# A change to a kernel

A Trainium2 kernel in raw Bass. Each change is traced through the code before it is run; then its result is given, and at the end why.

## The inputs

From the reference program:

~~~python
kernel_name = 'mk_decoder_preln_d1_seqx_r4_af1ab0'
~~~

The reference program's inputs, by name, type and shape:

~~~text
x: float32 [2, 512, 1024]
ctx_4096: float32 [2, 1024, 1024]
L0_attn_w_qkv: float32 [1536, 1024]
L0_attn_b_qkv: float32 [1536]
L0_attn_w_o: float32 [1024, 1024]
L0_attn_b_o: float32 [1024]
L0_xattn_x1_scale: float32 [1]
L0_xattn_x1_zp: float32 [1]
L0_xattn_x2_scale: float32 [1]
L0_xattn_x2_zp: float32 [1]
L0_ffn_W_org: float32 [1024, 1024]
L0_ffn_lora_down: float32 [8, 1024, 64]
L0_ffn_lora_up: float32 [8, 64, 1024]
L0_ffn_lora_keys: float32 [8, 128]
L0_ffn_Wq: float32 [128, 1024]
~~~

## The kernel

This version passes the check below. Parts that the changes do not touch are left out, as marked.

~~~python
from contextlib import ExitStack
import concourse.bass as bass
from concourse import mybir
F32 = mybir.dt.float32
F32R = mybir.dt.float32r
BF16 = mybir.dt.bfloat16
I32 = mybir.dt.int32
ALU = mybir.AluOpType
ACT = mybir.ActivationFunctionType
AX_X = mybir.AxisListType.X
P = 128
B, S, D = 2, 512, 1024
HD = 32
NH, NKV = 32, 8
GROUP = NH // NKV
NT = S // P
KD = D // P
CHUNKS = NKV // 2
QW = 2 * GROUP * HD
KW = 2 * HD
CW = QW + 2 * KW
NW = 512
NN = D // NW
# ... lines 24 to 26 left out
KCTX = 1024 // P
# ... lines 28 to 32 left out
ROUND = 12582912.0
HALF_RANGE = 128.0
W_SLOTS = 8
STAGE_SLOTS = 4
# ... lines 37 to 40 left out
DMA_LATENCY = 2000
# ... lines 42 to 45 left out
class Program:
# ... lines 47 to 54 left out
    def issue(self, engine, call, after=(), signal=None, by=1, n=NW):
        at = self.clock[engine]
        for token in after:
            if token is None:
                continue
            at = max(at, self.time[token])
            name, value = token
            if self.waited[engine].get(name, 0) < value:
                self.waited[engine][name] = value
                self.queue[engine].append(("wait", name, value))
        self.queue[engine].append(("do", call, signal, by))
        fixed, per_column = COST[engine]
        self.clock[engine] = done = at + fixed + per_column * n
        if engine == "sync":
            self.clock[engine] = at + fixed
            self.dma_clock = max(self.dma_clock, at) + per_column * n
            done = self.dma_clock + DMA_LATENCY
        if signal is None:
            return None
        assert self.owner.setdefault(signal, engine) == engine
        self.value[signal] = self.value.get(signal, 0) + by
        token = signal, self.value[signal]
        self.time[token] = done + SIGNAL[engine]
        return token
# ... lines 79 to 87 left out
def decoder_layer(nc, x, ctx_kv, w_qkv, b_qkv, w_o, b_o, w_org, lora_down, lora_up, keys, w_q,
                  quant, rope, ident, ident_b, mask_b, out):
    prog = Program()
    with ExitStack() as stack:
        def sb(name, shape, dt=F32):
            return stack.enter_context(nc.sbuf_tensor(name, shape, dt))
        def bank(name):
            return stack.enter_context(nc.psum_tensor(name, [P, 512], F32))
        act_t = [sb(f"act_t{i}", [P, 2, KD, S], F32R) for i in range(3)]
        NORM_T, ATTN_T, FFN_T, LORA_T = (0, 2), (1, 0), (1, 0), (2, 1)
        def quantised_t(b, k):
            return act_t[1][:, 0, k, :] if b == 0 else act_t[2][:, k // 4, 4 + k % 4, :]
        xres = sb("xres", [P, NT, D])
        xnorm = sb("xnorm", [P, 2, D])
        w_hi = sb("w_hi", [P, W_SLOTS, NW], F32R)
        w_lo = sb("w_lo", [P, W_SLOTS, NW], F32R)
        stage = sb("stage", [P, STAGE_SLOTS, NW])
# ... lines 105 to 112 stand in the diff
        prob = prob_all[:, 0:P_SLOTS, :]
        prob_t = prob_all[:, P_SLOTS:P_SLOTS + PROBT_SLOTS, :]
        residual = [xres, prob_all[:, 0:NT * D // S, :].rearrange("p (t a) c -> p t (a c)", t=NT)]
        neg_max = sb("neg_max", [P, 2, NT * GROUP])
        row_sum = sb("row_sum", [P, 2, NT * GROUP])
        inv_sum = sb("inv_sum", [P, NT * GROUP])
# ... lines 119 to 133 stand in the diff
        mean_var = sb("mean_var", [P, NT, 2])
        ln_s = sb("ln_s", [P, 4, NT])
        ln_i = sb("ln_i", [P, 2, NT], I32)
        tok_sum = sb("tok_sum", [P, NT, KD])
        mean_t = sb("mean_t", [P, KD])
        mean_r = sb("mean_r", [P, KD, 2], F32R)
        route = sb("route", [P, 2])
        query_w = rope_tmp[:, 0, :]
        soft = sb("soft", [P, 4])
        coef = sb("coef", [P, 2, E])
# ... lines 144 to 148 left out
        misc_bank = bank("misc")
        ready = {}
        issue = prog.issue
        for name in ["misc", "xnorm0", "xnorm1", "bias", "dense0", "dense1", "pv", "inv_wide",
# ... lines 153 to 157 left out
        take = ready.pop
        streams = {}
        single = []
        PRIORITY = {"single": 0, "values": 1, "turn": 2, "heads": 3, "score": 3, "norm": 4, "normed": 4,
                    "invert": 0, "fetch": 5, "start": 6, "bias": 5, "prepare": 5, "dense": 6}
        def add(stream, engines, needs, fn):
            streams.setdefault(stream, []).append((engines, needs, fn))
        def then(engines, needs, fn):
            single.append((engines, needs, fn))
        def order_steps():
            while True:
                best = None
                heads = [(name, steps[0]) for name, steps in streams.items() if steps]
                heads += [("single", step) for step in single]
                for name, step in heads:
                    engines, needs, _ = step
                    if any(k not in ready for k in needs):
                        continue
                    at = max([prog.time.get(ready[k], 0.0) for k in needs] + [0.0])
                    for engine in engines:
                        free = prog.clock[engine]
                        start = max(free, at)
                        if name in ATTENTION and at <= free + SLACK:
                            start = free
                        if engine != "tensor" and len(engines) > 1:
                            start += WORK.get((engine, len(engines)), 0)
                        key = (start, PRIORITY[name])
                        if best is None or key < best[0]:
                            best = (key, name, step, engine)
# ... lines 187 to 197 left out
        def copy(engine, dst, src, after, name, n):
            if engine == "scalar":
                return issue(engine, lambda e: e.activation(dst, src, ACT.Copy), after=after,
                             signal=f"a_{name}", n=n)
            return issue(engine, lambda e: e.tensor_copy(dst, src), after=after,
                         signal=f"{engine[0]}_{name}", n=n)
        def offset(engine, dst, src, after, name, n):
            if engine == "scalar":
                return issue(engine, lambda e: e.activation(dst, src, ACT.Copy, bias=-(ROUND + HALF_RANGE)),
                             after=after, signal=f"a_{name}", n=n)
            return issue(engine, lambda e: e.tensor_scalar(dst, src, -(ROUND + HALF_RANGE), None, ALU.add),
                         after=after, signal=f"v_{name}", n=n / 2)
        def subtract(engine, dst, a, b, after, name, n):
            return issue(engine, lambda e: e.tensor_tensor(dst, a, b, ALU.subtract), after=after,
                         signal=f"{engine[0]}_{name}", n=n)
        def load(dst, src, name):
            ready[name] = issue("sync", lambda e: e.dma_start(dst, src), signal=f"dma_{name}", by=16)
        def load_constants():
            load(rope_sb[:, :, :, :], rope.rearrange("(t p) a j -> p t a j", p=P), "rope")
            load(identb_sb[:, :], ident_b, "identb")
            load(mask_sb[:, :], mask_b, "mask")
            load(keys_sb[:, :], keys, "keys")
            load(quant_sb[:, :], quant.to_broadcast([P, 4]), "quant")
# ... lines 221 to 232 stand in the diff
            p = len(pieces)
            pieces.append((kind, source, width))
            s, slot = p % STAGE_SLOTS, f"w{p % W_SLOTS}"
            raw = stage[:, s, 0:width]
            dst = raw if len(source.shape) == 2 else raw.rearrange("p (a c) -> p a c", a=source.shape[1])
            hi, lo = slot_hi(p, 0, width), slot_lo(p, 0, width)
            def fetch(_):
                ready[("landed", p)] = issue("sync", lambda e: e.dma_start(dst, source), n=width,
                                             after=[take(f"stage{s}")], signal=f"dma_stage{s}", by=16)
            def round_off(engine):
                ready[("hi", p)] = copy(engine, hi, raw, [ready[("landed", p)], take(slot)], "whi", width)
                then(["vector", "gpsimd"], [("hi", p)], rest)
            def rest(engine):
                ready[("piece", p)] = ready[f"stage{s}"] = subtract(
                    engine, lo, raw, hi.bitcast(F32), [ready[("hi", p)], ready[("landed", p)]], "wlo", width)
            def scale_low(_):
                ready[("scaled", p)] = scale_clip_low(raw, 2, width, [ready[("landed", p)], ready["quant_sb"]], "qctx")
                then(["vector"], [("scaled", p)], high_round)
            def high_round(_):
                ready[("rounded", p)] = clip_high_round(raw, width, [ready[("scaled", p)]], "qctx")
                then(["vector", "scalar"], [("rounded", p), slot], centre)
            def centre(engine):
                after = [ready[("rounded", p)], take(slot)]
                ready[("piece", p)] = ready[f"stage{s}"] = offset(engine, hi, raw, after, "qctx", width)
            add("fetch", ["sync"], [f"stage{s}"], fetch)
            if kind == "split":
                add("prepare", ["scalar"], [("landed", p), slot], round_off)
            else:
                add("prepare", ["scalar"], [("landed", p), "quant_sb"], scale_low)
# ... lines 262 to 266 left out
        def scale_clip_low(raw, which, n, after, name):
            return issue("scalar", lambda e: e.activation(
                raw, raw, ACT.Relu, bias=quant_sb[:, which + 1:which + 2], scale=inv_scale[:, which:which + 1]),
                after=after, signal=f"a_{name}", n=n)
        def clip_high_round(raw, n, after, name):
            return issue("vector", lambda e: e.tensor_scalar(raw, raw, 255.0, ROUND, ALU.min, ALU.add),
                         after=after, signal=f"v_{name}", n=n / 2)
        def ln_step(call, after=(), n=1):
            return issue("vector", call, after=after, signal="v_ln", n=n)
        def norm_stats(src, t, key, after):
            ln_step(lambda e: e.bn_stats(stats[:, t % 2, 0, :], src[:, 0:512]),
                    after + [ready.get(("stats_free", t % 2))], 512)
            token = ln_step(lambda e: e.bn_stats(stats[:, t % 2, 1, :], src[:, 512:1024]), (), 512)
            ready[("stats_free", t % 2)] = ready[(key, 0)] = ln_step(
# ... lines 281 to 284 left out
            chain = [lambda e: e.tensor_scalar(ve, var, EPS, None, ALU.add),
                     lambda e: e.tensor_scalar(bits, ve.bitcast(I32), 1, None, ALU.logical_shift_right),
                     lambda e: e.tensor_scalar(guess, bits, -1.0, RSQRT_SEED, ALU.mult, ALU.add),
                     lambda e: e.tensor_scalar(vh, ve, -0.5, None, ALU.mult)]
            for i in range(3):
                g = guess.bitcast(F32) if i == 0 else y
                chain.append(lambda e, g=g: e.scalar_tensor_tensor(tmp, g, vh, g, ALU.mult, ALU.mult))
                chain.append(lambda e, g=g: e.scalar_tensor_tensor(y, tmp, 1.5, g, ALU.add, ALU.mult))
            def link(i):
                def run(_):
                    ready[(key, i + 1)] = ln_step(chain[i], [ready[(key, i)]])
                    if i + 1 < len(chain):
                        link(i + 1)
                    else:
                        ready[key] = ready[(key, i + 1)]
                then(["vector"], [(key, i)], run)
            link(0)
        def norm_apply(src, dst, t, after):
            return ln_step(lambda e: e.tensor_scalar(dst, src, mean_var[:, t, 0:1], ln_s[:, 2, t:t + 1],
                                                     ALU.subtract, ALU.mult), after, D)
        def layer_norm(b, t, needs, key, then_what):
            slot = f"xnorm{t % 2}"
            def measure(_):
                norm_stats(residual[b][:, t, :], t, (key, "root"), [ready[k] for k in needs])
                then(["vector"], [slot, (key, "root")], apply)
            def apply(_):
                ready[key] = norm_apply(residual[b][:, t, :], xnorm[:, t % 2, :], t,
# ... lines 312 to 340 stand in the diff
        tiles_begun = [0]
        def gemm(name, count, kts, width, pids, moving_is_weight, act, needs, finish, finish_needs=lambda n: [],
                 engine="vector", passes=3, sum_first=False,
                 keep_first=False):
            tiles = ([-1] if sum_first else []) + list(range(count))
            for n in tiles:
                turn = tiles_begun[0] % 2
                tiles_begun[0] += 1
                bank, dst = f"dense{turn}", dense_bank[turn]
                for k in range(kts):
                    p = pids[k]
                    if n < 0:
                        pairs = [(ones_r[:, :], slot_hi(p, 0, width))]
# ... lines 354 to 362 left out
                    def multiply(_, n=n, k=k, p=p, pairs=pairs, bank=bank, dst=dst):
                        after = [ready[("piece", p)]] + [ready[x] for x in needs(n, k)]
                        if k == 0:
                            after.append(take(bank))
# ... lines 367 to 374 left out
                        if k == kts - 1:
                            ready[(name, n, "sum")] = token
                            then([engine], [(name, n, "sum")] + finish_needs(n),
                                 lambda _: finish(n, dst, token, bank))
                    add("dense", ["tensor"], [("piece", p)] + list(needs(n, k)) + ([bank] if k == 0 else []),
                        multiply)
        def halves_of(region):
            return lambda t, half: [region[:, part, 4 * half:4 * half + 4, t * P:(t + 1) * P] for part in range(2)]
        def norm_inputs(b):
            for t in range(NT):
                key = ("normed1", b, t)
# ... lines 386 to 391 left out
                for half in range(2):
                    bank, psum = (f"probt{half}", probt_bank[half]) if b == 0 else ("misc", misc_bank)
                    add("normed", ["tensor"], [key, bank], transpose_half(
                        xres[:, t, :], halves_of(act_t[NORM_T[b]]), t, half, [key], 2, bank, psum,
                        ("norm1", b, t, half), ("xres_free", b, t) if half else None))
        def load_x(b, t, free, key, res=xres):
# ... lines 398 to 417 left out
        def project(n):
# ... lines 419 to 428 left out
            def finish(t, src, token, bank):
                dst = qkv[:, buf, t, :]
                done = issue("vector", lambda e: e.tensor_tensor(dst, src[:, 0:CW], bias[:, :], ALU.add),
# ... lines 432 to 436 left out
                def turn_both(_):
                    ready[("qkv", n, t)] = rotate(buf, t, QW, 2, rotate(buf, t, 0, 2 * GROUP, done))
                then(["gpsimd"], [("biased", n, t), "rope"], turn_both)
            src_t = act_t[NORM_T[b]]
            gemm(("project", n), NT, KD, CW, pids, True,
                 lambda t, k, part: src_t[:, part, k, t * P:(t + 1) * P],
                 lambda t, k: [("norm1", b, t, k // 4)] + (slot_read if k == KD - 1 else []), finish,
                 lambda t: [("bias", n)] + slot_read)
        def out_project(b):
            res = residual[b]
            free = [("xres_free", 1, t) for t in range(NT)] if b == 0 else [("pv", groups - 1, NT - 1)]
            for t in range(NT):
                then(["sync"], free, lambda _, t=t: load_x(
                    b, t, [ready[k] for k in free], ("x_again", b, t), res))
            def load_bo(_):
                ready[("bo", b)] = issue("sync", lambda e: e.dma_start(xnorm[:, 0, :], b_o.to_broadcast([P, D])),
                                         after=[take("xnorm0")], signal="dma_bo", by=16, n=D)
                for t in range(NT):
                    then(["gpsimd"], [("bo", b), ("x_again", b, t)], lambda _, t=t: add_bo(t))
            def add_bo(t):
                ready[("x_bias", b, t)] = issue("gpsimd", lambda e: e.tensor_tensor(
                    res[:, t, :], res[:, t, :], xnorm[:, 0, :], ALU.add),
                    after=[ready[("bo", b)], ready[("x_again", b, t)]], signal="g_xbias", n=D)
                if all(("x_bias", b, t) in ready for t in range(NT)):
                    ready["xnorm0"] = ready[("x_bias", b, t)]
            then(["sync"], ["xnorm0"] + free, load_bo)
            src_t = act_t[ATTN_T[b]]
            for nb in range(NN):
                pids = [add_piece("split", w_o[k * P:(k + 1) * P, nb * NW:(nb + 1) * NW], NW)
                        for k in range(KD)]
                def finish(t, src, token, bank, nb=nb):
                    dst = residual[b][:, t, nb * NW:(nb + 1) * NW]
                    ready[("attended", b, t, nb)] = ready[bank] = issue(
                        "vector", lambda e: e.tensor_tensor(dst, src[:, :], dst, ALU.add),
                        after=[token, ready[("x_bias", b, t)]], signal="v_res")
                    if nb == NN - 1:
                        layer_norm(b, t, [("attended", b, t, nb)], ("plain2", b, t), lambda: quantise_tile(b, t))
                gemm(("out", b, nb), NT, KD, NW, pids, True,
                     lambda t, k, part: src_t[:, part, k, t * P:(t + 1) * P],
                     lambda t, k: [("attn", b, k)], finish, lambda t: [("x_bias", b, t)])
        def quantise_tile(b, t):
            tile = xnorm[:, t % 2, :]
            def first(_):
# ... lines 480 to 487 stand in the diff
            dst = halves_of(act_t[FFN_T[b]])
            if which == 2 and b == 1:
                def dst(t, half):
                    return act_t[2][:, half, 4:8, t * P:(t + 1) * P], None
# ... lines 492 to 536 stand in the diff
                        for k in range(KCTX)]
                first, ctx_sum = pids[0], slot_lo(pids[0], 0, NW)
                def finish(t, src, token, bank, nb=nb, first=first, ctx_sum=ctx_sum):
                    if t < 0:
                        ready[("ctx_sum", b, nb)] = ready[bank] = issue("vector", lambda e: e.tensor_scalar(
                            ctx_sum, src[:, :], shift[:, 1:2], None, ALU.mult),
                            after=[token, ready["quant_sb"]], signal="v_cross")
                        return
                    done = issue("vector", lambda e: e.scalar_tensor_tensor(
                        src[:, :], src[:, :], row_corr[:, t:t + 1], ctx_sum, ALU.add, ALU.add),
                        after=[token, ready[("row_corr", b, t)], ready[("ctx_sum", b, nb)]], signal="v_cross")
                    if t == NT - 1:
                        ready[f"w{first % W_SLOTS}"] = done
                    dst = residual[b][:, t, nb * NW:(nb + 1) * NW]
                    ready[("cross", b, t, nb)] = ready[bank] = issue(
                        "vector", lambda e: e.scalar_tensor_tensor(
                            dst, src[:, :], scale12[:, 0:1], dst, ALU.mult, ALU.add),
                        after=[done], signal="v_cross")
                    if nb == NN - 1:
                        layer_norm(b, t, [("cross", b, t, nb)], ("normed3", b, t), lambda: transposes(b, t, 3))
                gemm(("cross", b, nb), NT, KCTX, NW, pids, True,
                     lambda t, k, part: quantised_t(b, k)[:, t * P:(t + 1) * P],
                     lambda t, k: ["ones"] + ([("norm2", b, t, k // 4)] if t >= 0 else []), finish,
                     lambda t, nb=nb: [] if t < 0 else [("row_corr", b, t), ("ctx_sum", b, nb)],
                     passes=1, sum_first=True, keep_first=True)
        def base_product(b):
            src_t = act_t[FFN_T[b]]
            for nb in range(NN):
                pids = [add_piece("split", w_org[k * P:(k + 1) * P, nb * NW:(nb + 1) * NW], NW)
                        for k in range(KD)]
                def finish(t, src, token, bank, nb=nb):
                    dst = residual[b][:, t, nb * NW:(nb + 1) * NW]
                    ready[("base", b, t, nb)] = ready[bank] = issue(
                        "vector", lambda e: e.tensor_tensor(dst, src[:, :], dst, ALU.add),
                        after=[token, ready[("normed3", b, t)]], signal="v_res")
                gemm(("base", b, nb), NT, KD, NW, pids, True,
                     lambda t, k, part: src_t[:, part, k, t * P:(t + 1) * P],
                     lambda t, k: [("norm3", b, t, k // 4)], finish)
        def lora_down_product(b):
            src_t, lora_t = act_t[FFN_T[b]], act_t[LORA_T[b]]
            wq_pieces = [add_piece("split", w_q.rearrange("(k p) c -> p k c", p=P)[:, 4 * j:4 * j + 4, :], NW)
                         for j in range(2)]
            def v(call, after=()):
# ... lines 580 to 586 stand in the diff
                ready[("mean_r", b)] = v(lambda e: e.tensor_tensor(
                    mean_r[:, :, 1], mean_t[:, :], mean_r[:, :, 0].bitcast(F32), ALU.subtract), [t])
            def query(_):
                free = take("misc")
                for k in range(KD):
                    p = wq_pieces[k // 4]
                    a = (k % 4) * P
                    for i, w in enumerate((slot_hi(p, a, a + P), slot_lo(p, a, a + P))):
                        token = issue("tensor", lambda e, k=k, i=i, w=w: e.matmul(
                            misc_bank[:, 0:2], w, mean_r[:, k, :], start=(k == 0 and i == 0),
                            stop=(k == KD - 1 and i == 1)),
                            after=[ready[("mean_r", b)], ready[("piece", p)], free], signal="t_small", n=60)
                    ready[f"w{p % W_SLOTS}"] = token
                ready[("query_sum", b)] = token
                then(["vector"], [("query_sum", b)], spread)
            def spread(_):
                t = v(lambda e: e.tensor_copy(route[:, :], misc_bank[:, 0:2]), [ready[("query_sum", b)]])
                ready["misc"] = t
                t = v(lambda e: e.tensor_scalar(route[:, 0:1], route[:, 0:1], route[:, 1:2], None, ALU.add),
# ... lines 606 to 608 left out
                then(["tensor"], [("query", b), "misc", "keys"], weigh)
            def weigh(_):
                token = issue("tensor", lambda e: e.matmul(misc_bank[:, 0:E], query_w, keys_sb[:, :],
                                                           start=True, stop=True),
                              after=[ready[("query", b)], ready["keys"], take("misc")], signal="t_small", n=60)
                t = v(lambda e: e.tensor_reduce(soft[:, 0:1], misc_bank[:, 0:E], AX_X, ALU.max, negate=True),
                      [token])
                t = v(lambda e: e.tensor_scalar(soft[:, 1:2], soft[:, 0:1], ROUTE_SCALE, None, ALU.mult), [t])
                t = ready["misc"] = issue("scalar", lambda e: e.activation(
                    coef[:, 0, :], misc_bank[:, 0:E], ACT.Exp, bias=soft[:, 1:2], scale=ROUTE_SCALE,
                    accum_out=soft[:, 2:3]), after=[t], signal="a_route", n=1)
                t = v(lambda e: e.reciprocal(soft[:, 3:4], soft[:, 2:3]), [t])
                t = v(lambda e: e.tensor_scalar(coef[:, 1, :], coef[:, 0, :], soft[:, 3:4], None, ALU.mult), [t])
# ... lines 622 to 628 stand in the diff
                hi, lo = lora_t[:, 0, m, :], lora_t[:, 1, m, :]
                c = coef_rows[:, m:m + 1]
                done = ready[("lora_hi", b, m)] = issue(
                    "scalar", lambda e: e.activation(hi, src[:, :], ACT.Copy, scale=c),
                    after=[token, ready[("coef", b)]], signal="a_lora")
                def rest(_):
                    ready[("lora", b, m)] = ready[bank] = issue("vector", lambda e: e.scalar_tensor_tensor(
                        lo, src[:, :], c, hi.bitcast(F32), ALU.mult, ALU.subtract), after=[done], signal="v_lora")
                then(["vector"], [("lora_hi", b, m)], rest)
            gemm(("down", b), KR, KD, ER, pids, False, lambda m, k, part: src_t[:, part, k, :],
                 lambda m, k: [("norm3", b, t, k // 4) for t in range(NT)], finish_down,
                 lambda m: [("coef", b)], "scalar")
        def lora_up_product(b, nb):
# ... lines 642 to 644 left out
            def finish(t, src, token, bank):
                dst = residual[b][:, t, nb * NW:(nb + 1) * NW]
                done = ready[("summed", b, t, nb)] = ready[bank] = issue(
                    "vector", lambda e: e.tensor_tensor(dst, src[:, :], dst, ALU.add),
                    after=[token, ready[("base", b, t, nb)]], signal="v_res")
                def store(_):
                    ready[("stored", b, t, nb)] = issue("sync", lambda e: e.dma_start(
                        out[b, t * P:(t + 1) * P, nb * NW:(nb + 1) * NW], dst),
                        after=[done], signal=f"dma_out{t}_{nb}", by=16)
                then(["sync"], [("summed", b, t, nb)], store)
# ... lines 655 to 657 left out
        def build_heads(gi, i):
            n, gl = divmod(gi, 2)
            buf = n % 2
            def split(name, parts, src, heads, dst, dst_free, key):
                slot = f"{name}_parts{i % 2}"
                shape = [P, heads, 2, HD]
                wide = src.rearrange("p (h d) -> p h d", d=HD).unsqueeze(2).to_broadcast(shape)
                if name == "q":
                    v4 = parts[:, i % 2, 0:heads, :, :].rearrange("p h (two part) d -> p h two part d", part=2)
                    hi, lo = v4[:, :, :, 0, :], v4[:, :, :, 1, :]
# ... lines 668 to 679 stand in the diff
                    then(["tensor"], [(key, "parts"), "misc"] + dst_free, turn)
                def turn(_):
# ... lines 682 to 691 stand in the diff
                    ready[key] = ready["misc"] = copy(
                        engine, dst, misc_bank[:, 0:heads * P].rearrange("p (h c) -> p h c", h=heads),
                        [ready[(key, "turned")]] + [ready[k] for k in dst_free], "heads", heads * P)
                add("heads", ["scalar"], [("qkv", n, i), slot] + dst_free, round_off)
            if gl == 0:
                split("k", k_parts, qkv[:, buf, i, QW:QW + KW], 2, k_t[:, buf, :, i * P:(i + 1) * P],
                      [("exp", gi - 3, NT - 1, GROUP - 1)] if n >= 2 else [], ("k_t", n, i))
            split("q", q_parts, qkv[:, buf, i, gl * P:(gl + 1) * P], GROUP, q_t[:, :, i * P:(i + 1) * P],
                  [("exp", gi - 1, i, GROUP - 1)] if gi else [], ("q_t", gi, i))
        def scores(gi, i, h):
            n, gl = divmod(gi, 2)
            buf, u, length = n % 2, (gi * NT + i) * GROUP + h, (i + 1) * P
            dst, col, s = score_bank[u % 2], i * GROUP + h, u % P_SLOTS
            bank, row = f"score{u % 2}", f"prob{s}"
            summed = [("inv_sum", gi - 2)] if gi >= 2 else []
            def multiply(_):
                issue("tensor", lambda e: e.matmul(dst[:, 0:length], q_t[:, h, i * P:length],
                                                   k_t[:, buf, gl, 0:length], start=True, stop=False),
                      after=[ready[("q_t", gi, i)], ready[("k_t", n, i)], take(bank)], n=length)
                ready[("score", u)] = issue("tensor", lambda e: e.matmul(
                    dst[:, length - P:length], identb_sb[:, :], mask_sb[:, :], start=False, stop=True),
                    after=[ready["identb"], ready["mask"]], signal="t_score", n=P)
                then(["vector"], [("score", u)], maximum)
            def maximum(_):
                ready[("max", u)] = issue("vector", lambda e: e.tensor_reduce(
                    neg_max[:, gi % 2, col:col + 1], dst[:, 0:length], AX_X, ALU.max, negate=True),
                    after=[ready[("score", u)]], signal="v_max", n=length)
                then(["scalar"], [("max", u), row] + summed, exponentials)
            def exponentials(_):
                ready[("exp", gi, i, h)] = ready[bank] = issue("scalar", lambda e: e.activation(
                    prob[:, s, 0:length], dst[:, 0:length], ACT.Exp, bias=neg_max[:, gi % 2, col:col + 1],
                    accum_out=row_sum[:, gi % 2, col:col + 1]),
                    after=[ready[("max", u)], take(row)] + [ready[k] for k in summed], signal="a_exp",
                    n=length + 100)
            add("score", ["tensor"], [("q_t", gi, i), ("k_t", n, i), bank, "identb", "mask"], multiply)
        def turn_probabilities(gi, i, h):
            u = (gi * NT + i) * GROUP + h
# ... lines 729 to 731 left out
            def turn(_):
                free = take(bank)
# ... lines 734 to 746 left out
        def values(gi, i):
# ... lines 748 to 750 left out
            def multiply(_):
                a = QW + KW + gl * HD
                free = [take("pv")] if i == 0 else []
# ... lines 754 to 764 left out
        def normalise(gi):
# ... lines 766 to 768 left out
            def invert(_):
                ready[("inv_sum", gi)] = issue("vector", lambda e: e.reciprocal(inv_sum[:, :], row_sum[:, gi % 2, :]),
                                               after=[ready[last], ready.get(("wide", gi - 1))], signal="v_inv", n=16)
                then(["scalar"], [("inv_sum", gi), "inv_wide"], spread)
            def spread(_):
                ready[("wide", gi)] = issue("scalar", lambda e: e.activation(
                    inv_wide[:, :, :, :].rearrange("p i h d -> p (i h) d"),
                    inv_sum[:, :].unsqueeze(2).to_broadcast([P, NT * GROUP, HD]), ACT.Copy),
                    after=[ready[("inv_sum", gi)], take("inv_wide")], signal="a_wide")
                then(["tensor"], [("wide", gi), "misc"], turn)
            def turn(_):
                free = take("misc")
                for i in range(NT):
                    t = issue("tensor", lambda e, i=i: e.transpose(
                        misc_bank[:, i * P:(i + 1) * P],
                        inv_wide[:, i, :, :].rearrange("p h d -> p (h d)"), ident_sb[:, :]),
                        after=[ready[("wide", gi)], free], signal="t_inv" if i == NT - 1 else None, n=2 * P)
                ready[("wide_t", gi)] = t
                then(["scalar"], [("wide_t", gi)], take_out)
            def take_out(_):
                ready[("inv_rows", gi)] = ready["misc"] = issue(
                    "scalar", lambda e: e.activation(attn, misc_bank[:, :], ACT.Copy),
                    after=[ready[("wide_t", gi)]], signal="a_inv")
                then(["vector"], [("inv_rows", gi), ("pv", gi, NT - 1)], multiply)
            def multiply(_):
                ready[("attn_out", gi)] = ready["pv"] = issue(
                    "vector", lambda e: e.tensor_tensor(attn, pv_bank[:, :], attn, ALU.mult),
                    after=[ready[("inv_rows", gi)], ready[("pv", gi, NT - 1)]], signal="v_attn")
                then(["scalar"], [("attn_out", gi)], round_off)
            def round_off(_):
                ready[("attn_hi", gi)] = issue("scalar", lambda e: e.activation(dst[:, 0, g, :], attn, ACT.Copy),
                                               after=[ready[("attn_out", gi)]], signal="a_attn")
                then(["vector", "gpsimd"], [("attn_hi", gi)], rest)
            def rest(engine):
                ready["inv_wide"] = ready[("attn", b, g)] = subtract(
                    engine, dst[:, 1, g, :], attn, dst[:, 0, g, :].bitcast(F32), [ready[("attn_hi", gi)]], "attn", 512)
            add("invert", ["vector"], [last] + [("wide", gi - 1)][:gi], invert)
        groups = B * NKV
        units = [(gi, i, h) for gi in range(groups) for i in range(NT) for h in range(GROUP)]
        for gi in range(groups):
            for i in range(NT):
                build_heads(gi, i)
                for h in range(GROUP):
                    scores(gi, i, h)
                    turn_probabilities(gi, i, h)
# ... lines 814 to 820 stand in the diff
        norm_inputs(0)
        for t in range(NT):
            then(["sync"], [("xres_free", 0, t)], lambda _, t=t: load_x(
                1, t, [ready[("xres_free", 0, t)]], ("x", 1, t)))
        norm_inputs(1)
        for n in range(6):
            project(n)
        out_project(0)
        project(6)
        cross_product(0)
# ... lines 831 to 839 left out
        for nb in range(NN):
            lora_up_product(1, nb)
        order_steps()
        final = [ready[("stored", b, t, nb)] for b in range(B) for t in range(NT) for nb in range(NN)]
# ... lines 844 to 862 left out
def kernel(x, ctx_4096, L0_attn_w_qkv, L0_attn_b_qkv, L0_attn_w_o, L0_attn_b_o, L0_xattn_x1_scale,
# ... lines 864 to 869 left out
    halves = np.concatenate([np.arange(0, HD, 2), np.arange(1, HD, 2)])
# ... lines 871 to 908 left out
~~~

## The check

Each version is built for the chip and then run in the instruction-level simulator with its race detector on. The run must end, and the outputs must be finite and agree with the reference within bounds. A version can fail by a data race, a semaphore race, a deadlock, NaN or inf, wrong values, a read of memory that it has not written, or a refusal by the build. The simulator fills memory that was never written with NaN and refuses most reads of bytes that still belong to an earlier tile. The race detector takes semaphore waits and drains, with what follows from them, as order. Queue order serves between TensorE's matmuls and transposes, except in the row-tile case below; on another engine it does not order a compute instruction's write after an earlier compute instruction's read, whatever the distance. It also counts as data races, when nothing orders them, two engines on one PSUM bank and 32-partition quadrant, reads included; two matmuls from different row tiles of one tiling mode into one bank and quadrant; and two Pool instructions in which different Q7 cores both read or both write the same 16 partitions, the cores being counted from each operand's start partition. A wait on an engine's compute instruction covers its earlier compute instructions. Most reads of SBUF or PSUM bytes last written under another tensor's name are refused, padding included.

## Change 1, to the kernel above

~~~diff
--- before.py
+++ after.py
@@ -105,8 +105,8 @@
         qkv = sb("qkv", [P, 2, NT, CW])
         bias = sb("bias", [P, CW])
         rope_tmp = sb("rope_tmp", [P, 4, QW // 2])
-        q_parts = sb("q_parts", [P, 2, GROUP, 4, HD])
-        k_parts = sb("k_parts", [P, 2, 2, 4, HD])
+        q_parts = sb("q_parts", [P, 2, GROUP, 4, HD], F32R)
+        k_parts = sb("k_parts", [P, 2, 2, 4, HD], F32R)
         q_t = sb("q_t", [P, GROUP, S], F32R)
         k_t = sb("k_t", [P, 2, 2, S], F32R)
         prob_all = sb("prob_all", [P, P_SLOTS + PROBT_SLOTS, S])
@@ -119,15 +119,16 @@
         inv_wide = sb("inv_wide", [P, NT, GROUP, HD])
         attn = inv_wide[:, :, :, :].rearrange("p i h d -> p (i h d)")
         rope_sb = sb("rope_sb", [P, NT, 4, HD // 2])
-        ident_sb = sb("ident_sb", [P, P])
+        ident_r = sb("ident_r", [P, P], F32R)
+        ident_sb = ident_r[:, :].bitcast(F32)
         identb_sb = sb("identb_sb", [P, P], BF16)
         mask_sb = sb("mask_sb", [P, P], BF16)
-        ones = sb("ones", [P, 1])
         ones_r = sb("ones_r", [P, P], F32R)
         keys_sb = sb("keys_sb", [P, E])
         quant_sb = sb("quant_sb", [P, 4])
         inv_scale = sb("inv_scale", [P, 4])
         shift = sb("shift", [P, 4])
+        shift_sum = sb("shift_sum", [P, 1])
         scale12 = sb("scale12", [P, 1])
         row_corr = sb("row_corr", [P, NT])
         stats = sb("stats", [P, 2, 2, 6])
@@ -221,12 +222,13 @@
             def work_out(_):
                 def const(call, after=()):
                     return issue("vector", call, after=after, signal="v_const", n=1)
-                const(lambda e: e.memset(ones[:, :], 1.0))
                 ready["ones"] = const(lambda e: e.memset(ones_r[:, :].bitcast(F32), 1.0))
                 const(lambda e: e.reciprocal(inv_scale[:, :], quant_sb[:, :]), [ready["quant"]])
                 const(lambda e: e.tensor_tensor(scale12[:, :], quant_sb[:, 0:1], quant_sb[:, 2:3], ALU.mult))
+                t = const(lambda e: e.tensor_scalar(
+                    shift[:, :], quant_sb[:, :], -1.0, HALF_RANGE, ALU.mult, ALU.add))
                 ready["quant_sb"] = const(lambda e: e.tensor_scalar(
-                    shift[:, :], quant_sb[:, :], -1.0, HALF_RANGE, ALU.mult, ALU.add))
+                    shift_sum[:, :], shift[:, 1:2], float(KCTX * P), None, ALU.mult), [t])
             then(["vector"], ["quant"], work_out)
         pieces = []
         def add_piece(kind, source, width):
@@ -312,29 +314,33 @@
                                         [take(slot), ready[(key, "root")]])
                 then_what()
             then(["vector"], needs, measure)
-        def transpose_half(src_tile, dst, t, half, needs, parts, bank, psum, done_key, read_key=None):
-            src = psum[:, :].rearrange("p (k c) -> p k c", k=4)
+        def transpose_half(src_tile, dst, t, half, needs, parts, bank, psum, done_key, read_key=None,
+                           sums=None):
+            wide = psum[:, :] if parts == 2 else psum[:, :].bitcast(BF16)[:, 0:4 * P]
+            unit = ident_sb if parts == 2 else identb_sb[:, :]
+            src = wide.rearrange("p (k c) -> p k c", k=4)
             hi, lo = dst(t, half)
             def turn(_):
-                after = [ready[k] for k in needs] + [take(bank), ready["ident"]]
+                after = [ready[k] for k in needs] + [take(bank), ready["ident" if parts == 2 else "identb"]]
                 for j in range(4):
                     k = 4 * half + j
                     token = issue("tensor", lambda e, j=j, k=k: e.transpose(
-                        psum[:, j * P:(j + 1) * P], src_tile[:, k * P:(k + 1) * P], ident_sb[:, :]),
-                        after=after, signal="t_xt" if j == 3 else None, n=P * 2)
+                        wide[:, j * P:(j + 1) * P], src_tile[:, k * P:(k + 1) * P], unit), after=after, signal="t_xt" if j == 3 else None, n=P * parts)
                 ready[(done_key, "turned")] = token
                 if read_key:
                     ready[read_key] = token
                 then(["scalar"], [(done_key, "turned")], evacuate)
             def evacuate(engine):
-                take_out = copy if parts == 2 else offset
-                done = take_out(engine, hi, src, [ready[(done_key, "turned")]], "xt", 512)
+                done = copy(engine, hi, src, [ready[(done_key, "turned")]], "xt", 512)
                 if parts == 1:
                     ready[done_key] = ready[bank] = done
                 else:
                     ready[(done_key, "hi")] = done
                     then(["vector"], [(done_key, "hi")], rest)
             def rest(engine):
+                if sums:
+                    ready[(done_key, "sums")] = issue("vector", lambda e: e.tensor_reduce(sums[0], src, AX_X, ALU.add),
+                                                      after=[ready[(done_key, "hi")], sums[1]], signal="v_small")
                 ready[done_key] = ready[bank] = subtract(engine, lo, src, hi.bitcast(F32),
                                                          [ready[(done_key, "hi")]], "xt", 512)
             return turn
@@ -480,8 +486,20 @@
                 ready[("scaled2", b, t)] = scale_clip_low(tile, 0, D, [ready[("plain2", b, t)], ready["quant_sb"]], "qx")
                 then(["vector"], [("scaled2", b, t)], second)
             def second(_):
-                ready[("normed2", b, t)] = clip_high_round(tile, D, [ready[("scaled2", b, t)]], "qx")
+                ready[("rounded2", b, t)] = clip_high_round(tile, D, [ready[("scaled2", b, t)]], "qx")
+                then(["scalar"], [("rounded2", b, t)], third)
+            def third(_):
+                ready[("normed2", b, t)] = issue("scalar", lambda e: e.activation(
+                    tile.bitcast(BF16)[:, 0:D], tile, ACT.Copy, bias=-(ROUND + HALF_RANGE),
+                    accum_out=row_corr[:, t:t + 1]),
+                    after=[ready[("rounded2", b, t)], ready.get(("cross", b - 1, t, NN - 1))],
+                    signal="a_qx", n=D)
+                then(["vector"], [("normed2", b, t)], correct)
                 transposes(b, t, 2)
+            def correct(_):
+                ready[("row_corr", b, t)] = issue("vector", lambda e: e.tensor_scalar(
+                    row_corr[:, t:t + 1], row_corr[:, t:t + 1], shift_sum[:, 0:1], shift[:, 3:4],
+                    ALU.add, ALU.mult), after=[ready[("normed2", b, t)]], signal="v_small", n=1)
             then(["scalar"], [("plain2", b, t)], first)
         def transposes(b, t, which):
             tile, slot = xnorm[:, t % 2, :], f"xnorm{t % 2}"
@@ -492,45 +510,11 @@
             normed = (f"normed{which}", b, t)
             for half in range(2):
                 bank, psum = ("misc", misc_bank) if b == 0 else (f"probt{half}", probt_bank[half])
-                then(["tensor"], [normed, bank], transpose_half(
-                    tile, dst, t, half, [normed], 1 if which == 2 else 2, bank, psum,
-                    (f"norm{which}", b, t, half), (slot + "_read", half) if which == 3 or half == 0 else slot))
-            def quantised_sums(_):
-                free = take("misc")
-                for k in range(KD):
-                    token = issue("tensor", lambda e, k=k: e.matmul(
-                        misc_bank[:, 0:2], quantised_t(b, k)[:, t * P:(t + 1) * P], ones_r[:, 0:2],
-                        start=(k == 0), stop=(k == KD - 1)),
-                        after=[ready[("norm2", b, t, half)] for half in range(2)] + [free, ready["ones"]],
-                        signal="t_small" if k == KD - 1 else None, n=60)
-                ready[("row_sum2", b, t)] = token
-                then(["vector"], [("row_sum2", b, t)], correct)
-            def correct(_):
-                a = issue("vector", lambda e: e.tensor_scalar(
-                    row_corr[:, t:t + 1], shift[:, 1:2], float(KCTX * P), None, ALU.mult),
-                    after=[ready["quant_sb"], ready.get(("cross", b - 1, t, NN - 1))], signal="v_small", n=1)
-                a = issue("vector", lambda e: e.tensor_tensor(
-                    row_corr[:, t:t + 1], misc_bank[:, 0:1], row_corr[:, t:t + 1], ALU.add),
-                    after=[ready[("row_sum2", b, t)], a], signal="v_small", n=1)
-                ready["misc"] = a
-                ready[("row_corr", b, t)] = issue("vector", lambda e: e.tensor_tensor(
-                    row_corr[:, t:t + 1], row_corr[:, t:t + 1], shift[:, 3:4], ALU.mult),
-                    after=[a], signal="v_small", n=1)
-            def token_sums(_):
-                free = take("misc")
-                for k in range(KD):
-                    token = issue("tensor", lambda e, k=k: e.matmul(
-                        misc_bank[:, k:k + 1], tile[:, k * P:(k + 1) * P], ones[:, 0:1],
-                        start=True, stop=True), after=[ready[normed], free],
-                        signal="t_small" if k == KD - 1 else None, n=60)
-                ready[slot] = ready[("sums3", b, t)] = token
-                then(["vector"], [("sums3", b, t)], take_sums)
-            def take_sums(_):
-                ready[("tok_sum", b, t)] = ready["misc"] = issue("vector", lambda e: e.tensor_copy(
-                    tok_sum[:, t, :], misc_bank[:, 0:KD]),
-                    after=[ready[("sums3", b, t)], ready.get(("mean", b - 1))], signal="v_small", n=1)
-            halves = [(f"norm{which}", b, t, half) for half in range(2)]
-            then(["tensor"], halves + ["misc", "ones"], quantised_sums if which == 2 else token_sums)
+                sums = (tok_sum[:, t, 4 * half:4 * half + 4], ready.get(("mean", b - 1))) if which == 3 else None
+                needs = [normed, bank] + ([(f"norm{which}", b, t, 0, "turned")] if half else [])
+                then(["tensor"], needs, transpose_half(
+                    tile if which == 3 else tile.bitcast(BF16), dst, t, half, [normed], 1 if which == 2 else 2, bank, psum,
+                    (f"norm{which}", b, t, half), slot if half else (f"norm{which}", b, t, 0, "turned"), sums))
         def cross_product(b):
             for nb in range(NN):
                 pids = [add_piece("quantise", ctx_kv[b, k * P:(k + 1) * P, nb * NW:(nb + 1) * NW], NW)
@@ -580,7 +564,7 @@
                 return issue("vector", call, after=after, signal="v_route", n=1)
             def mean(_):
                 t = v(lambda e: e.tensor_reduce(mean_t[:, :], tok_sum[:, :, :].rearrange("p t k -> p k t"),
-                                                AX_X, ALU.add), [ready[("tok_sum", b, t)] for t in range(NT)])
+                                                AX_X, ALU.add), [ready[("norm3", b, t, 1)] for t in range(NT)])
                 t = v(lambda e: e.tensor_scalar(mean_t[:, :], mean_t[:, :], 1.0 / S, None, ALU.mult), [t])
                 ready[("mean", b)] = t
                 t = v(lambda e: e.tensor_copy(mean_r[:, :, 0], mean_t[:, :]), [t])
@@ -622,7 +606,7 @@
                 pairs = coef[:, 1, :].rearrange("p (m two) -> p m two", two=2)
                 v(lambda e: e.tensor_copy(coef_rows[0:RANK, :], pairs[0:RANK, :, 0]), [t])
                 ready[("coef", b)] = v(lambda e: e.tensor_copy(coef_rows[RANK:P, :], pairs[RANK:P, :, 1]))
-            add("dense", ["vector"], [("tok_sum", b, t) for t in range(NT)] + [("qkv", B * CHUNKS - 1, NT - 1)], mean)
+            add("dense", ["vector"], [("norm3", b, t, 1) for t in range(NT)] + [("qkv", B * CHUNKS - 1, NT - 1)], mean)
             add("dense", ["tensor"], [("mean_r", b), "misc"] + [("piece", p) for p in wq_pieces], query)
             pids = [add_piece("split", lora_down[k * P:(k + 1) * P, :], ER) for k in range(KD)]
             def finish_down(m, src, token, bank):
@@ -668,12 +652,12 @@
                 else:
                     hi, lo = parts[:, i % 2, 0:heads, 0:2, :], parts[:, i % 2, 0:heads, 2:4, :]
                 def round_off(_):
-                    ready[(key, "hi")] = issue("scalar", lambda e: e.activation(hi.bitcast(F32R), wide, ACT.Copy),
+                    ready[(key, "hi")] = issue("scalar", lambda e: e.activation(hi, wide, ACT.Copy),
                                                after=[ready[("qkv", n, i)], take(slot)], signal="a_split",
                                                n=heads * 2 * HD)
                     then(["vector", "gpsimd"], [(key, "hi")], rest)
                 def rest(engine):
-                    ready[(key, "parts")] = subtract(engine, lo.bitcast(F32R), wide, hi, [ready[(key, "hi")]],
+                    ready[(key, "parts")] = subtract(engine, lo, wide, hi.bitcast(F32), [ready[(key, "hi")]],
                                                      "split", heads * 2 * HD)
                     if name == "q":
                         ready[("q_parts", gi, i)] = ready[(key, "parts")]
@@ -682,10 +666,10 @@
                     free = take("misc")
                     for h in range(heads):
                         token = issue("tensor", lambda e, h=h: e.transpose(
-                            misc_bank[:, h * P:(h + 1) * P],
-                            parts[:, i % 2, h, :, :].rearrange("p a d -> p (a d)"), ident_sb[:, :]),
+                            misc_bank[:, h * P:(h + 1) * P].bitcast(F32R),
+                            parts[:, i % 2, h, :, :].rearrange("p a d -> p (a d)"), ident_r[:, :]),
                             after=[ready[(key, "parts")], free, ready["ident"]],
-                            signal="t_heads" if h == heads - 1 else None, n=2 * P)
+                            signal="t_heads" if h == heads - 1 else None, n=P)
                     ready[slot] = ready[(key, "turned")] = token
                     then(["scalar", "vector"], [(key, "turned")], evacuate)
                 def evacuate(engine):
@@ -814,7 +798,11 @@
                 values(gi, i)
             normalise(gi)
         load_x(0, 0, [], ("x", 0, 0))
-        load(ident_sb[:, :], ident, "ident")
+        load(xnorm[:, 0, 0:P], ident, "raw_ident")
+        def take_ident(engine):
+            ready["ident"] = ready["xnorm0"] = copy(engine, ident_r[:, :], xnorm[:, 0, 0:P],
+                                                    [ready["raw_ident"], take("xnorm0")], "ident", P)
+        then(["scalar"], ["raw_ident"], take_ident)
         for t in range(1, NT):
             add("start", ["sync"], [], lambda _, t=t: load_x(0, t, [], ("x", 0, t)))
         add("start", ["sync"], [], lambda _: load_constants())
~~~

### Trace

1. Hunks in order.
 - `q_parts` and `k_parts` become F32R.
 - `ident_sb` becomes an F32 view of the new `ident_r`. `ones` goes and `shift_sum` [P,1] arrives.
 - `work_out` loses one memset and gains a second step that writes `shift_sum`.
 - `transpose_half` gets a BF16 form for `parts == 1` (banks misc or probt0/1), takes its offset out of the evacuation, and gets an optional `sums` reduce into `tok_sum`.
 - `quantise_tile` gains `third` (in place to BF16, sum into `row_corr`) and a one-instruction `correct`.
 - `transposes` loses the two matmul sum blocks; half 1 now needs half 0 turned and releases the xnorm slot.
 - `mean` waits on `("norm3", b, t, 1)`.
 - Head splitting and turning go to F32R, with output `misc_bank[...].bitcast(F32R)`.
 - `ident` is loaded into `xnorm[:, 0, 0:P]` and copied to `ident_r` by ScalarE.

2. Space and names. `ones` (4 bytes) leaves and `shift_sum` (4 bytes) enters, so there is no growth. `ident_sb` has the same bytes as `ident_r` under one tensor name, so reads through the view meet the name that wrote them. The visible uses of `ident_sb[:, :]` slice an access pattern, which is legal. The printed lines hold no remaining use of `ones`; the key `"ones"` is still set by the `ones_r` memset.

3. Constants. `shift` is written with token `t`, and `shift_sum` is written after `[t]`. `ready["quant_sb"]` is the last of the `v_const` series, so a wait on it covers `inv_scale`, `scale12` and `shift`. The first const that reads `quant_sb` carries `[ready["quant"]]`, and the later ones stand behind that wait on the same queue.

4. Identity. Can a transpose be issued before `ready["ident"]` exists? `norm_inputs` lists needs `[key, bank]` only, while `turn` evaluates `ready["ident"]`. The key used to be set by `load` before `order_steps`; now it is set when `take_ident` is picked. `order_steps` picks the smallest start. `raw_ident` follows x(0,0) on the DMA clock, at one default load of 512 columns later. The turn needs `("normed1", 0, 0)`: two 512-column `bn_stats`, the aggregate, ten chained small steps (4 + 3*2) and a 1024-column apply, each behind the last. Its start therefore lies after more than 2000 Vector columns plus about a dozen signal delays, against one DMA row piece. The COST lines are left out, but a DMA of 512 fp32 columns over 128 partitions is 256 KiB, below 1 µs at the rates the Trainium skill gives, while the Vector work is beyond 2 µs. `take_ident` has priority 0, and other Scalar work at that time is weight preparation whose pieces land later. It is picked first.

5. The xnorm0 scratch. Could another step pop `"xnorm0"` before `take_ident`? `norm_inputs` transposes `xres[:, t, :]` itself. The first printed users are `load_bo`, which needs `("xres_free", 1, t)` and so needs transposes that need ident, and `layer_norm` after `out_project`. `take_ident` pops the initial entry and puts back the `a_ident` token; `load_bo` waits on that before its DMA overwrites. The copy itself waits on `dma_raw_ident`. Closed.

6. Head turning. `hi` (F32R) is written by ScalarE, `lo` (F32R) by Vector or Pool from `wide` minus `hi.bitcast(F32)`. Then the transpose has F32R input, F32R `ident_r` (also produced as F32R) and F32R output, 4 bytes wide. A transpose writes its input dtype uncast (the Trainium skill's PSUM page), so the types match. The parts are already rounded and the transpose keeps them. h=0 writes columns 0:128, h=3 writes 384:512: one bank. The evacuation waits for the last `t_heads`.

7. In-place `third`. It reads 1024 fp32 words (4096 bytes) and writes 1024 BF16 (2048 bytes) from the same start. Element i is read at byte 4i and written at 2i, never ahead of an unread element in ascending order. Values are ROUND+q minus (ROUND+128), integers from -128 to 127, exact in BF16. The sum is at most 131072 in size, exact in fp32, and lands in an F32 column. `a_qx` has ScalarE as owner in both of its uses.

8. `row_corr`. Old: (sum + shift1*1024)*shift3. New: `(row_corr + shift_sum)*shift3` with `shift_sum = shift1*KCTX*P = shift1*1024`. Equal. `correct` waits on `normed2`, hence on the accumulator write; the constants follow through `first`, which waited on `quant_sb` on the same ScalarE. For b=1 the overwrite waits on `("cross", 0, t, 1)`. Is that key present when `third` runs? Tiles of `out(1,1)` need dense banks that the cross(0) finishes had to release, if `cross_product(0)` precedes `out_project(1)` in the dense stream; that order is in left-out lines 831 to 839, though the printed start puts `cross_product(0)` right before them. Present.

9. BF16 transposes. `wide` is the bank as BF16, columns 0:512 (bytes 0 to 1023). Each j writes 128 adjacent elements, at byte 256j: even length and 4-byte-aligned starts, which is the case where the Trainium skill's PSUM page says each element lands in place. Input and `identb_sb` are BF16. `identb` is loaded at the start steps and named in `after`. ScalarE may read BF16 from PSUM. `hi` is [P,4,P] F32R and `src` is [P,4,P]. With the offset already applied, `copy` gives the old value.

10. Keys of the halves. `turn` sets `(done_key, "turned")`, a nested tuple, while half 1 needs the flat `("norm3", b, t, 0, "turned")`. Does anything set the flat one? Half 0's `read_key` is exactly that flat tuple, and `ready[read_key] = token`. So there is no deadlock. Half 1 sets `ready[slot]`; its token is after half 0's on `t_xt`, so the slot is free only when both have read the tile. With b=0 both halves use misc: half 0's release precedes half 1's `take`.

11. Token sums. `tensor_reduce` of [P,4,128] over X gives the sum over 128 tokens for each feature, [P,4] into `tok_sum[:, t, 4*half:...]`, the same as the old tile-transposed matmul with ones. It waits for `hi`, so ScalarE has left the bank, and the bank is released by the later `subtract` on Vector. `mean` waits only for half 1: is half 0's reduce always earlier? With b=1 the banks differ, but half 0 is turned first, its evacuation is appended first and ready first, and ties keep the first entry (`key < best[0]`). So `rest` for half 0 is issued earlier on Vector and is covered by half 1's wait.

12. The wait on `("mean", b - 1)` is now fetched when `transposes(1, t, 3)` is called, not at the write. If `mean(0)` were not issued by then, the write would carry no wait of its own for its read. The call comes from cross(1) tile finishes; `mean(0)` sits in the same in-order dense stream. The lines that place `lora_down_product(0)` are left out. The b=1 quantised data going to k 4:8 of `act_t[2]`, with `LORA_T` for b=0 at `act_t[2]`, shows that the lora data of batch 0 is meant to be alive then, so `mean(0)` is earlier.

13. Removed matmuls. They read `act_t` and the tile only; later writers of those wait on newer tensor tokens, which cover the earlier ones. `tok_sum` readers and the `row_corr` key have their new producers.

14. Weighing. No certain fault was found. The riskiest new accesses are the early `ready["ident"]` lookup, closed by the long norm chain before `("normed1", 0, 0)`, and the tok_sum overwrite, closed by `ready.get(("mean", b - 1))` together with the dense order. What remains is the left-out schedule and cost lines. The forecast is a pass.

Verdict before the run: it passes the check (chance of passing: 82 in 100).

### Result

The version passed the check.

## Why change 1 passed

A near version failed with a data race:

~~~text
PsumBankConflict: PSUM bank conflict (core 0): Activation READ(misc) and the earlier DVE READ(misc) both use PSUM bank 7, partitions 0-31, and nothing orders them: the earlier instruction is DVE instruction #856 and engine Activation is only synchronized with DVE instructions through #846.
Prior Instruction I-4400 : DVE TensorReduce wait:S[t_xt]>=25 out=[dt.float32@tok_sum_set:[[32, 128], [1, 4]]] in=[dt.float32@misc_set:[[512, 128], [128, 4], [1, 128]]] op=AluOpType.add axis=AxisListType.X  update:S[v_small]++1
[cut]
~~~

From that version to this one (the hunks that bear on the fault; 3 others are left out):

~~~diff
--- before.py
+++ after.py
@@ -341,5 +341,5 @@
                 if sums:
                     ready[(done_key, "sums")] = issue("vector", lambda e: e.tensor_reduce(sums[0], src, AX_X, ALU.add),
-                                                      after=[ready[(done_key, "turned")], sums[1]], signal="v_small")
+                                                      after=[ready[(done_key, "hi")], sums[1]], signal="v_small")
                 ready[done_key] = ready[bank] = subtract(engine, lo, src, hi.bitcast(F32),
                                                          [ready[(done_key, "hi")]], "xt", 512)
~~~

Evacuation and sums read one PSUM bank from two engines. `evacuate` has ScalarE copy `src` to `hi`, and `rest` then has VectorE reduce the same `src` into `sums[0]`. What keeps them apart is `after=[ready[(done_key, "hi")], sums[1]]`. The semaphore of the ScalarE copy must arrive before the reduce starts, and the bank is released only by the later `subtract`.

In the near version the reduce waited on `ready[(done_key, "turned")]`, the transpose's token. `then(["vector"], [(done_key, "hi")], rest)` only delays when the step is placed in VectorE's queue; it makes no wait. The message shows this: the DVE TensorReduce carries `wait:S[t_xt]>=25`, writes `tok_sum_set`, reads `misc_set`, and nothing orders it against an Activation READ(misc). The Activation instruction is not named; likely it is the `hi` copy of the same half. The `subtract` did wait on `hi`, but it stands behind the reduce and cannot protect it.

The deciding rule, in the check and the Trainium skill's PSUM page, is that two engines may not touch one bank and quadrant together, reads included. The skill measures ScalarE-read with VectorE-read as raising the collision error on trn2.

The trace in hindsight. The forecast was right. Step 11 decided it: "It waits for `hi`, so ScalarE has left the bank". Step 14 nevertheless ranked the identity lookup and the `tok_sum` overwrite as riskiest and left out this bank read.
Step 13 is false in "They read `act_t` and the tile only": the removed matmuls also read `ones_r[:, 0:2]` and `ones[:, 0:1]`.
Step 4 rested on COST lines that are left out. Steps 8 and 12 rested on the unprinted placing of the later products, and step 12 inferred the place of `mean(0)` from buffer use. The result settles these doubts for the built schedule in the simulator, along with step 7's in-place narrowing and step 9's BF16 output; no chip run is shown.

To carry over. When a change adds a second engine's read of a PSUM bank that another engine is evacuating, check that a wait orders the two reads, such as the other engine's token in the new instruction's own `after`; a scheduling condition such as the `needs` of `then` makes no semaphore wait.
